# A change to a kernel

A Trainium2 kernel in Tile for eight cores. Each change is traced through the code before it is run; then its result is given, and at the end why.

## The inputs

From the reference program:

~~~python
kernel_name = 'mk_prb_d1_jaxref_r4_49d362'
~~~

The reference program's inputs, by name, type and shape, before any split over the cores:

~~~text
L0_attn_x: bfloat16 [4, 512, 512]
L0_attn_Win: bfloat16 [2048, 512]
L0_attn_Wconv: bfloat16 [1024, 1, 4]
L0_attn_bconv: bfloat16 [1024]
L0_attn_Wx: bfloat16 [160, 1024]
L0_attn_Wdt: bfloat16 [1024, 128]
L0_attn_bdt: bfloat16 [1024]
L0_attn_Wout: bfloat16 [512, 1024]
L0_attn_A_log: bfloat16 [1024, 16]
L0_attn_D: bfloat16 [1024]
L0_ffn_w_gating: bfloat16 [2, 512, 2048]
L0_ffn_w_linear: bfloat16 [2048, 512]
~~~

## The kernel

This version passes the check below.

~~~python
import concourse.bass as bass
import concourse.tile as tile
from concourse import mybir
from concourse.libnrt import PhysicalAddress, get_dma_mask_from_physical, logical_to_physical_core_id
from concourse.masks import make_identity
BF = mybir.dt.bfloat16
F16 = mybir.dt.float16
F32 = mybir.dt.float32
I16 = mybir.dt.int16
AF = mybir.ActivationFunctionType
ALU = mybir.AluOpType
POOL = mybir.EngineType.Pool
GROUPS = [list(range(8))]
L = 512
H = 512
NT = 4
ND = 4
N = 16
R = 128
NK = 8
EPS = 1e-5
S8 = 2.0 ** -8
RC = 1.5 * 2.0 ** 30
def input_shard_spec():
    b = ("core_a", "core_b")
    return {
        "L0_attn_x": (b, None, None),
        "L0_attn_Wconv": ("hbm", None, None),
        "L0_attn_bconv": ("hbm",),
        "L0_attn_Wx": (None, "hbm"),
        "L0_attn_Wdt": ("hbm", None),
        "L0_attn_bdt": ("hbm",),
        "L0_attn_Wout": (None, "hbm"),
        "L0_attn_A_log": ("hbm", None),
        "L0_attn_D": ("hbm",),
        "L0_ffn_w_gating": (None, None, "hbm"),
        "L0_ffn_w_linear": ("hbm", None),
    }
def _pair_send(tc, cc, dst, src_of_rank, sem):
    for arm in tc.SwitchCoreId([POOL]):
        lg = arm.logical
        me = lg % 8
        peer = lg - me + (me ^ 1)
        pp = logical_to_physical_core_id(peer, arm.node_id_4, trn_type="TRN2")
        pa = PhysicalAddress.from_phys(pp)
        mask = get_dma_mask_from_physical(arm.pa.phys, pp)
        cc.remote_dma(dst, src_of_rank(me), remote_sem=sem, pid=pa.pnc,
                      routing_id=arm.pa.rid, dma_engine_mask=mask)
def kernel(tc: tile.TileContext, ins: dict, outs: list) -> None:
    nc = tc.nc
    x_d, Win_d = ins["L0_attn_x"], ins["L0_attn_Win"]
    out_d = outs[0]
    half = nc.sync.partition_id() % 2
    vhalf = nc.vector.partition_id() % 2
    with (
        tc.sbuf_pool(name="sb", bufs=1) as sb,
        tc.sbuf_pool(name="wk", bufs=2) as wk,
        tc.psum_pool(name="ps", bufs=2) as ps,
    ):
        x = sb.tile([128, NT, H], BF, name="x")
        nc.sync.dma_start(out=x[:], in_=x_d[0].rearrange("(t p) h -> p t h", p=128))
        win = sb.tile([128, 8, H], BF, name="win", tag="s1")
        nc.sync.dma_start(out=win[:, 0:4, :], in_=Win_d[bass.ds(half * 512, 512), :].rearrange("(t p) h -> p t h", p=128))
        wcv = sb.tile([128, ND, 4], BF, name="wcv")
        nc.gpsimd.dma_start(out=wcv[:], in_=ins["L0_attn_Wconv"][:, :, :].rearrange("(t p) o k -> p t (o k)", p=128))
        smal = sb.tile([128, 3, ND], BF, name="smal")
        for i, k in enumerate(("L0_attn_bconv", "L0_attn_bdt", "L0_attn_D")):
            nc.gpsimd.dma_start(out=smal[:, i, :], in_=ins[k][:].rearrange("(t p) -> p t", p=128))
        alog = sb.tile([128, ND, N], BF, name="alog")
        nc.gpsimd.dma_start(out=alog[:], in_=ins["L0_attn_A_log"][:, :].rearrange("(t p) n -> p t n", p=128))
        wx = sb.tile([128, H], BF, name="wx")
        wx2 = sb.tile([32, H], BF, name="wx2")
        nc.scalar.dma_start(out=wx[:], in_=ins["L0_attn_Wx"][0:128, :])
        nc.scalar.dma_start(out=wx2[:], in_=ins["L0_attn_Wx"][128:160, :])
        nc.sync.dma_start(out=win[:, 4:8, :], in_=Win_d[bass.ds(half * 512 + 1024, 512), :].rearrange("(t p) h -> p t h", p=128))
        wdt = sb.tile([128, ND, R], BF, name="wdt")
        nc.scalar.dma_start(out=wdt[:], in_=ins["L0_attn_Wdt"][:, :].rearrange("(t p) r -> p t r", p=128))
        wg = sb.tile([128, 2, 4, 1024], BF, name="wg", tag="big")
        for g in range(2):
            nc.sync.dma_start(out=wg[:, g], in_=ins["L0_ffn_w_gating"][g].rearrange("(k p) f -> p k f", p=128))
        wl = sb.tile([128, NK, H], BF, name="wl")
        nc.sync.dma_start(out=wl[:], in_=ins["L0_ffn_w_linear"][:, :].rearrange("(k p) f -> p k f", p=128))
        wo = sb.tile([128, 4, H], BF, name="wo")
        nc.sync.dma_start(out=wo[:], in_=ins["L0_attn_Wout"][:, :].rearrange("(k p) f -> p k f", p=128))
        idb = sb.tile([128, 128], BF, name="idb")
        make_identity(nc, idb[:])
        idh = sb.tile([128, 128], F16, name="idh")
        nc.vector.tensor_copy(idh[:], idb[:])
        sm = sb.tile([128, 3, ND], F32, name="sm")
        nc.vector.tensor_copy(sm[:], smal[:])
        st = sb.tile([128, NT, 6], F32, name="st")
        mv = sb.tile([128, NT, 2], F32, name="mv")
        rs = sb.tile([128, NT], F32, name="rs")
        rs8 = sb.tile([128, NT], F32, name="rs8")
        for t in range(NT):
            nc.vector.bn_stats(st[:, t, :], x[:, t, :])
            nc.vector.bn_aggr(mv[:, t, :], st[:, t, :])
        nc.vector.tensor_scalar(rs[:], mv[:, :, 1], EPS, None, ALU.add)
        nc.scalar.activation(rs[:], rs[:], AF.Sqrt)
        nc.vector.reciprocal(rs[:], rs[:])
        nc.vector.tensor_scalar(rs8[:], rs[:], S8, None, ALU.mult)
        xn = sb.tile([128, NT, H], BF, name="xn", tag="s3")
        xq = sb.tile([128, NT, H], F16, name="xq", tag="s4")
        for t in range(NT):
            nc.vector.tensor_scalar(xn[:, t, :], x[:, t, :], mv[:, t, 0:1], rs[:, t:t + 1], ALU.subtract, ALU.mult)
        for t in range(NT):
            nc.vector.tensor_scalar(xq[:, t, :], x[:, t, :], mv[:, t, 0:1], rs8[:, t:t + 1], ALU.subtract, ALU.mult)
        def qround(ap):
            v = ap.bitcast(I16)
            nc.vector.tensor_scalar(v, v, RC, RC, ALU.add, ALU.subtract)
        qround(xq[:])
        def transp(dst, srcs, ident, dt, eng):
            p = ps.tile([128, 512], dt, name="tp", tag="tp")
            w = 0
            for s in srcs:
                rows = s.shape[0]
                nc.tensor.transpose(p[:, w:w + rows], s, ident[:rows, :rows])
                w += rows
            if eng == "v":
                nc.vector.tensor_copy(dst, p[:, :w])
            else:
                nc.scalar.copy(dst, p[:, :w])
        winT = sb.tile([128, 4, 1024], BF, name="winT", tag="s2")
        xnT = sb.tile([128, 4, L], BF, name="xnT")
        for k in range(4):
            transp(winT[:, k, 0:512], [win[:, e, k * 128:(k + 1) * 128] for e in range(4)], idb, BF, "s")
        for k in range(4):
            transp(xnT[:, k, :], [xn[:, t, k * 128:(k + 1) * 128] for t in range(NT)], idb, BF, "v")
        dgc = sb.tile([128, ND, 4, 128], BF, name="dgc")
        wcf = sb.tile([128, ND, 4], F32, name="wcf")
        nc.gpsimd.tensor_copy(wcf[:], wcv[:])
        for d in range(ND):
            for k in range(4):
                nc.vector.tensor_scalar(dgc[:, d, k, :], idb[:], wcf[:, d, k:k + 1], None, ALU.mult)
        dgD = sb.tile([128, ND, 128], BF, name="dgD")
        for d in range(ND):
            nc.vector.tensor_scalar(dgD[:, d, :], idb[:], sm[:, 2, d:d + 1], None, ALU.mult)
        hsp = sb.tile([128, ND, L + 4], BF, name="hsp")
        nc.gpsimd.memset(hsp[:, :, 0:4], 0.0)
        u = sb.tile([128, ND, L], BF, name="u")
        for d in range(ND):
            p = ps.tile([128, L], F32, name="mm", tag="mm", bufs=4)
            for k in range(4):
                nc.tensor.matmul(p[:], winT[:, k, d * 128:(d + 1) * 128], xnT[:, k, :], start=(k == 0), stop=(k == 3))
            nc.scalar.copy(hsp[:, d, 4:], p[:])
        for d in range(ND):
            p = ps.tile([128, L], F32, name="mm", tag="mm", bufs=4)
            for k in range(4):
                nc.tensor.matmul(p[:], dgc[:, d, k, :], hsp[:, d, 1 + k:1 + k + L], start=(k == 0), stop=(k == 3))
            nc.scalar.activation(u[:, d, :], p[:], AF.Silu, bias=sm[:, 0, d:d + 1])
        wxT = sb.tile([128, ND, 160], BF, name="wxT")
        for d in range(ND):
            transp(wxT[:, d, :], [wx[:, d * 128:(d + 1) * 128], wx2[:, d * 128:(d + 1) * 128]], idb, BF, "v")
        wdtT = sb.tile([128, 512], BF, name="wdtT")
        transp(wdtT[:], [wdt[:, d, :] for d in range(ND)], idb, BF, "v")
        xp = sb.tile([128, 2, L], BF, name="xp")
        xr = sb.tile([128, 2, L], BF, name="xr")
        nc.gpsimd.memset(xp[:, 1, :], 0.0)
        p = ps.tile([128, L], F32, name="mm", tag="mm", bufs=4)
        for d in range(ND):
            nc.tensor.matmul(p[:], wxT[:, d, 0:128], u[:, d, :], start=(d == 0), stop=(d == 3))
        nc.vector.tensor_copy(xp[:, 0, :], p[:])
        p = ps.tile([128, L], F32, name="mm", tag="mm", bufs=4)
        for d in range(ND):
            nc.tensor.matmul(p[:32, :], wxT[:, d, 128:160], u[:, d, :], start=(d == 0), stop=(d == 3))
        nc.vector.tensor_copy(xp[0:32, 1, :], p[:32, :])
        with tc.collective(replica_groups=GROUPS, shared_outs=[xr[:]], sems=1, alternate_barrier_sems=True) as cc:
            _pair_send(tc, cc, xr[:], lambda r: xp[:], cc.sems[0])
            cc.wait_inc(cc.sems[0], 16, acquire=[xr[:]])
        for k in range(4):
            transp(winT[:, k, 512:1024], [win[:, 4 + e, k * 128:(k + 1) * 128] for e in range(4)], idb, BF, "v")
        sg = sb.tile([128, ND, L], BF, name="sg")
        for d in range(ND):
            p = ps.tile([128, L], F32, name="mm", tag="mm", bufs=4)
            for k in range(4):
                nc.tensor.matmul(p[:], winT[:, k, 512 + d * 128:512 + (d + 1) * 128], xnT[:, k, :], start=(k == 0), stop=(k == 3))
            nc.scalar.activation(sg[:, d, :], p[:], AF.Silu)
        xqT = sb.tile([128, 4, L], F16, name="xqT")
        for k in range(4):
            transp(xqT[:, k, :], [xq[:, t, k * 128:(k + 1) * 128] for t in range(NT)], idh, F16, "v")
        wgq = wg[:].bitcast(F16)
        for g in range(2):
            nc.vector.tensor_scalar(wgq[:, g], wg[:, g], S8, None, ALU.mult)
            qround(wg[:, g])
        wlq = wl[:].bitcast(F16)
        nc.vector.tensor_scalar(wlq, wl[:], S8, None, ALU.mult)
        qround(wl[:])
        act = sb.tile([128, NK, L], F16, name="act")
        for j in range(NK):
            pg = ps.tile([128, L], F32, name="mm", tag="mm", bufs=4)
            for k in range(4):
                nc.tensor.matmul(pg[:], wgq[:, 0, k, j * 128:(j + 1) * 128], xqT[:, k, :], start=(k == 0), stop=(k == 3))
            pu = ps.tile([128, L], F32, name="mm", tag="mm", bufs=4)
            for k in range(4):
                nc.tensor.matmul(pu[:], wgq[:, 1, k, j * 128:(j + 1) * 128], xqT[:, k, :], start=(k == 0), stop=(k == 3))
            g = wk.tile([128, L], BF, name="g")
            nc.scalar.activation(g[:], pg[:], AF.Gelu_apprx_tanh, scale=65536.0)
            nc.vector.scalar_tensor_tensor(act[:, j, :], pu[:], 256.0, g[:], ALU.mult, ALU.mult)
            qround(act[:, j, :])
        dtin = sb.tile([128, L], BF, name="dtin")
        nc.vector.tensor_add(dtin[:], xp[:, 0, :], xr[:, 0, :])
        bc = sb.tile([32, L], BF, name="bc")
        nc.vector.tensor_add(bc[:], xp[0:32, 1, :], xr[0:32, 1, :])
        bcb = sb.tile([128, 32, L], BF, name="bcb")
        for n0 in (0, 16, 8, 24):
            flat = wk.tile([1, 8, L], BF, name="flat", tag="dA")
            nc.sync.dma_start(out=flat[:], in_=bc[n0:n0 + 8, :])
            nc.gpsimd.partition_broadcast(bcb[:, n0:n0 + 8, :], flat[:])
        dt = sb.tile([128, ND, L], F32, name="dt", tag="s1")
        du = sb.tile([128, ND, L], BF, name="du", tag="s3")
        for d in range(ND):
            p = ps.tile([128, L], F32, name="mm", tag="mm", bufs=4)
            nc.tensor.matmul(p[:], wdtT[:, d * 128:(d + 1) * 128], dtin[:], start=True, stop=True)
            nc.scalar.activation(dt[:, d, :], p[:], AF.Softplus, bias=sm[:, 1, d:d + 1])
            nc.vector.tensor_mul(du[:, d, :], dt[:, d, :], u[:, d, :])
        aneg = sb.tile([128, ND, N], F32, name="aneg")
        nc.scalar.activation(aneg[:], alog[:], AF.Exp)
        nc.vector.tensor_scalar(aneg[:], aneg[:], -1.0, None, ALU.mult)
        woT = sb.tile([128, ND, H], BF, name="woT")
        for d in range(ND):
            transp(woT[:, d, :], [wo[:, k, d * 128:(d + 1) * 128] for k in range(4)], idb, BF, "v")
        ffo = sb.tile([128, NT, H], F32, name="ffo", tag="s2")
        for t in range(NT):
            p = ps.tile([128, L], F32, name="mm", tag="mm", bufs=4)
            for j in range(NK):
                nc.tensor.matmul(p[:], act[:, j, t * 128:(t + 1) * 128], wlq[:, j, :], start=(j == 0), stop=(j == NK - 1))
            nc.vector.tensor_scalar(ffo[:, t, :], p[:], 65536.0, None, ALU.mult)
            nc.vector.scalar_tensor_tensor(ffo[:, t, :], x[:, t, :], 0.5, ffo[:, t, :], ALU.mult, ALU.add)
        yg = sb.tile([128, ND, L], BF, name="yg", tag="s4")
        G = 4
        for d in range(ND):
            py = ps.tile([128, L], F32, name="y", tag="y")
            nc.tensor.matmul(py[:], dgD[:, d, :], u[:, d, :], start=True, stop=False)
            for n0 in range(0, N, G):
                dA = wk.tile([128, G, L], F32, name="dA")
                for j in range(G):
                    nc.scalar.activation(dA[:, j, :], dt[:, d, :], AF.Exp, scale=aneg[:, d, n0 + j:n0 + j + 1])
                nc.gpsimd.memset(dA[:, :, 0:1], 0.0)
                db = wk.tile([128, G, L], BF, name="db")
                nc.vector.tensor_mul(db[:], bcb[:, n0:n0 + G, :], du[:, d, :].unsqueeze(1).to_broadcast([128, G, L]))
                hh = wk.tile([128, G, L], BF, name="hh")
                nc.vector.tensor_tensor_scan(hh[:].rearrange("p g l -> p (g l)"), dA[:].rearrange("p g l -> p (g l)"),
                                             db[:].rearrange("p g l -> p (g l)"), 0.0, ALU.mult, ALU.add)
                hc = wk.tile([128, G, L], BF, name="hc")
                nc.vector.tensor_mul(hc[:], hh[:], bcb[:, 16 + n0:16 + n0 + G, :])
                for j in range(G):
                    nc.tensor.matmul(py[:], idb[:], hc[:, j, :], start=False, stop=(n0 + j == N - 1))
            nc.vector.tensor_mul(yg[:, d, :], py[:], sg[:, d, :])
        part = sb.tile([128, NT, H], BF, name="part")
        for t in range(NT):
            p = ps.tile([128, L], F32, name="mm", tag="mm", bufs=4)
            for d in range(ND):
                nc.tensor.matmul(p[:], yg[:, d, t * 128:(t + 1) * 128], woT[:, d, :], start=(d == 0), stop=(d == ND - 1))
            nc.vector.tensor_add(part[:, t, :], p[:], ffo[:, t, :])
        prt = sb.tile([128, 2, H], BF, name="prt")
        with tc.collective(replica_groups=GROUPS, shared_outs=[prt[:]], sems=1, alternate_barrier_sems=True) as cc:
            _pair_send(tc, cc, prt[:], lambda r: part[:, 2 * (1 - r % 2):2 * (1 - r % 2) + 2, :], cc.sems[0])
            cc.wait_inc(cc.sems[0], 16, acquire=[prt[:]])
        fin = sb.tile([128, 2, H], BF, name="fin")
        nc.vector.tensor_add(fin[:], prt[:], part[:, bass.ds(vhalf * 2, 2), :])
        every = sb.tile([128, 8, 2 * H], BF, name="every", tag="big")
        with tc.collective(replica_groups=GROUPS, shared_outs=[every[:]], sems=1, alternate_barrier_sems=True) as cc:
            cc.remote_dma_broadcast_einops(every[:], fin[:].rearrange("p t h -> p (t h)"), remote_sem=cc.sems[0], repeat="R p f -> S p R f")
            cc.wait_inc(cc.sems[0], 16, acquire=[every[:]])
        for r in range(8):
            eng = nc.sync if r % 2 == 0 else nc.scalar
            eng.dma_start(
                out=out_d[r // 2, (r % 2) * 256:(r % 2) * 256 + 256, :].rearrange("(t p) h -> p t h", p=128),
                in_=every[:, r, :].rearrange("p (t h) -> p t h", t=2))
~~~

## The check

Each version is built for the chip and then run in the instruction-level simulator with its race detector on. The run must end, and the outputs must be finite and agree with the reference within bounds. A version can fail by a data race, a semaphore race, a deadlock, NaN or inf, wrong values, a read of memory that it has not written, or a refusal by the build. The simulator fills memory that was never written with NaN and refuses most reads of bytes that still belong to an earlier tile. Tile gives a tile its slot at its first write; tiles of one tag take their slots in the order in which the code first writes them, while other ready work may be reordered; a deadlock over slots is found when the kernel is built.

## Change 1, to the kernel above

~~~diff
--- before.py
+++ after.py
@@ -10,6 +10,7 @@
 AF = mybir.ActivationFunctionType
 ALU = mybir.AluOpType
 POOL = mybir.EngineType.Pool
+ORDERED = {mybir.EngineType.PE, mybir.EngineType.Activation, mybir.EngineType.DVE}
 GROUPS = [list(range(8))]
 L = 512
 H = 512
@@ -21,6 +22,7 @@
 EPS = 1e-5
 S8 = 2.0 ** -8
 RC = 1.5 * 2.0 ** 30
+XC = 512 + 64 + 512
 def input_shard_spec():
     b = ("core_a", "core_b")
     return {
@@ -36,45 +38,48 @@
         "L0_ffn_w_gating": (None, None, "hbm"),
         "L0_ffn_w_linear": ("hbm", None),
     }
-def _pair_send(tc, cc, dst, src_of_rank, sem):
-    for arm in tc.SwitchCoreId([POOL]):
-        lg = arm.logical
-        me = lg % 8
-        peer = lg - me + (me ^ 1)
-        pp = logical_to_physical_core_id(peer, arm.node_id_4, trn_type="TRN2")
-        pa = PhysicalAddress.from_phys(pp)
-        mask = get_dma_mask_from_physical(arm.pa.phys, pp)
-        cc.remote_dma(dst, src_of_rank(me), remote_sem=sem, pid=pa.pnc,
-                      routing_id=arm.pa.rid, dma_engine_mask=mask)
+def _send(arm, cc, dst, src, peer_rank, sem):
+    lg = arm.logical
+    pp = logical_to_physical_core_id(lg - lg % 8 + peer_rank, arm.node_id_4, trn_type="TRN2")
+    pa = PhysicalAddress.from_phys(pp)
+    mask = get_dma_mask_from_physical(arm.pa.phys, pp)
+    cc.remote_dma(dst, src, remote_sem=sem, pid=pa.pnc, routing_id=arm.pa.rid, dma_engine_mask=mask)
+    return bin(mask).count("1")
 def kernel(tc: tile.TileContext, ins: dict, outs: list) -> None:
     nc = tc.nc
     x_d, Win_d = ins["L0_attn_x"], ins["L0_attn_Win"]
     out_d = outs[0]
+    pid = nc.partition_id()
     half = nc.sync.partition_id() % 2
     vhalf = nc.vector.partition_id() % 2
     with (
         tc.sbuf_pool(name="sb", bufs=1) as sb,
         tc.sbuf_pool(name="wk", bufs=2) as wk,
+        tc.tile_pool(name="dr", bufs=1, space=bass.MemoryType.DRAM) as dr,
         tc.psum_pool(name="ps", bufs=2) as ps,
+        tc.manual_schedule(engines=ORDERED),
     ):
+        V, S, P, T = nc.vector, nc.scalar, nc.gpsimd, nc.tensor
         x = sb.tile([128, NT, H], BF, name="x")
-        nc.sync.dma_start(out=x[:], in_=x_d[0].rearrange("(t p) h -> p t h", p=128))
+        for h in range(2):
+            nc.sync.dma_start(out=x[:, 2 * h:2 * h + 2], in_=x_d[0, 256 * h:256 * h + 256].rearrange("(t p) h -> p t h", p=128))
         win = sb.tile([128, 8, H], BF, name="win", tag="s1")
         nc.sync.dma_start(out=win[:, 0:4, :], in_=Win_d[bass.ds(half * 512, 512), :].rearrange("(t p) h -> p t h", p=128))
         wcv = sb.tile([128, ND, 4], BF, name="wcv")
-        nc.gpsimd.dma_start(out=wcv[:], in_=ins["L0_attn_Wconv"][:, :, :].rearrange("(t p) o k -> p t (o k)", p=128))
+        S.dma_start(out=wcv[:], in_=ins["L0_attn_Wconv"][:, :, :].rearrange("(t p) o k -> p t (o k)", p=128))
         smal = sb.tile([128, 3, ND], BF, name="smal")
-        for i, k in enumerate(("L0_attn_bconv", "L0_attn_bdt", "L0_attn_D")):
-            nc.gpsimd.dma_start(out=smal[:, i, :], in_=ins[k][:].rearrange("(t p) -> p t", p=128))
-        alog = sb.tile([128, ND, N], BF, name="alog")
-        nc.gpsimd.dma_start(out=alog[:], in_=ins["L0_attn_A_log"][:, :].rearrange("(t p) n -> p t n", p=128))
+        S.dma_start(out=smal[:, 0, :], in_=ins["L0_attn_bconv"][:].rearrange("(t p) -> p t", p=128))
         wx = sb.tile([128, H], BF, name="wx")
         wx2 = sb.tile([32, H], BF, name="wx2")
-        nc.scalar.dma_start(out=wx[:], in_=ins["L0_attn_Wx"][0:128, :])
-        nc.scalar.dma_start(out=wx2[:], in_=ins["L0_attn_Wx"][128:160, :])
+        S.dma_start(out=wx[:], in_=ins["L0_attn_Wx"][0:128, :])
+        S.dma_start(out=wx2[:], in_=ins["L0_attn_Wx"][128:160, :])
         nc.sync.dma_start(out=win[:, 4:8, :], in_=Win_d[bass.ds(half * 512 + 1024, 512), :].rearrange("(t p) h -> p t h", p=128))
         wdt = sb.tile([128, ND, R], BF, name="wdt")
-        nc.scalar.dma_start(out=wdt[:], in_=ins["L0_attn_Wdt"][:, :].rearrange("(t p) r -> p t r", p=128))
+        nc.sync.dma_start(out=wdt[:], in_=ins["L0_attn_Wdt"][:, :].rearrange("(t p) r -> p t r", p=128))
+        alog = sb.tile([128, ND, N], BF, name="alog")
+        nc.sync.dma_start(out=alog[:], in_=ins["L0_attn_A_log"][:, :].rearrange("(t p) n -> p t n", p=128))
+        for i, k in ((1, "L0_attn_bdt"), (2, "L0_attn_D")):
+            nc.sync.dma_start(out=smal[:, i, :], in_=ins[k][:].rearrange("(t p) -> p t", p=128))
         wg = sb.tile([128, 2, 4, 1024], BF, name="wg", tag="big")
         for g in range(2):
             nc.sync.dma_start(out=wg[:, g], in_=ins["L0_ffn_w_gating"][g].rearrange("(k p) f -> p k f", p=128))
@@ -85,185 +90,326 @@
         idb = sb.tile([128, 128], BF, name="idb")
         make_identity(nc, idb[:])
         idh = sb.tile([128, 128], F16, name="idh")
-        nc.vector.tensor_copy(idh[:], idb[:])
+        P.tensor_copy(idh[:], idb[:])
+        idx = sb.tile([128, 128], BF, name="idx")
+        P.tensor_scalar(idx[:], idb[:], 2.0 ** -17, None, ALU.mult)
+        hsp = sb.tile([128, ND, L + 4], BF, name="hsp", tag="s5")
+        P.memset(hsp[:, :, 0:4], 0.0)
+        xp = sb.tile([128, XC], BF, name="xp")
+        xr = sb.tile([128, XC], BF, name="xr")
+        P.memset(xp[:, 576:XC], 0.0)
+        wcf = sb.tile([128, ND, 4], F32, name="wcf")
         sm = sb.tile([128, 3, ND], F32, name="sm")
-        nc.vector.tensor_copy(sm[:], smal[:])
+        dgc = sb.tile([128, ND, 4, 128], BF, name="dgc")
+        dgD = sb.tile([128, ND, 128], BF, name="dgD")
+        P.tensor_copy(wcf[:], wcv[:])
+        for d in range(ND):
+            for k in range(4):
+                P.tensor_scalar(dgc[:, d, k, :], idb[:], wcf[:, d, k:k + 1], None, ALU.mult)
+        P.tensor_copy(sm[:], smal[:])
+        for d in range(ND):
+            P.tensor_scalar(dgD[:, d, :], idb[:], sm[:, 2, d:d + 1], None, ALU.mult)
+        NDA = 6
+        dAs = [sb.tile([128, 2, L], F32, name=f"dA{i}") for i in range(NDA)]
+        for t_ in dAs:
+            P.memset(t_[:, :, 0:1], 0.0)
+        warm = sb.tile([128, 1], F32, name="warm")
+        P.memset(warm[:], 1.0)
+        S.activation(warm[:], warm[:], AF.Sqrt)
+        def pst(tag, dt=F32, cols=L):
+            return ps.tile([128, cols], dt, name=tag, tag=tag)
+        def transp(dst, srcs, ident, dt, eng, tag):
+            p = pst(tag, dt)
+            w = 0
+            for s in srcs:
+                rows = s.shape[0]
+                T.transpose(p[:, w:w + rows], s, ident[:rows, :rows])
+                w += rows
+            src = p[:, :w]
+            if len(dst.shape) == 3:
+                src = src.rearrange("p (k t) -> p k t", k=dst.shape[1])
+            if eng == "v":
+                V.tensor_copy(dst, src)
+            else:
+                S.copy(dst, src)
+        def qround(ap):
+            v = ap.bitcast(I16)
+            V.tensor_scalar(v, v, RC, RC, ALU.add, ALU.subtract)
+        winT = sb.tile([128, 4, 1024], BF, name="winT")
+        xnT = sb.tile([128, 4, L], BF, name="xnT")
+        xqT = sb.tile([128, 4, L], F16, name="xqT")
         st = sb.tile([128, NT, 6], F32, name="st")
         mv = sb.tile([128, NT, 2], F32, name="mv")
         rs = sb.tile([128, NT], F32, name="rs")
         rs8 = sb.tile([128, NT], F32, name="rs8")
-        for t in range(NT):
-            nc.vector.bn_stats(st[:, t, :], x[:, t, :])
-            nc.vector.bn_aggr(mv[:, t, :], st[:, t, :])
-        nc.vector.tensor_scalar(rs[:], mv[:, :, 1], EPS, None, ALU.add)
-        nc.scalar.activation(rs[:], rs[:], AF.Sqrt)
-        nc.vector.reciprocal(rs[:], rs[:])
-        nc.vector.tensor_scalar(rs8[:], rs[:], S8, None, ALU.mult)
         xn = sb.tile([128, NT, H], BF, name="xn", tag="s3")
         xq = sb.tile([128, NT, H], F16, name="xq", tag="s4")
         for t in range(NT):
-            nc.vector.tensor_scalar(xn[:, t, :], x[:, t, :], mv[:, t, 0:1], rs[:, t:t + 1], ALU.subtract, ALU.mult)
-        for t in range(NT):
-            nc.vector.tensor_scalar(xq[:, t, :], x[:, t, :], mv[:, t, 0:1], rs8[:, t:t + 1], ALU.subtract, ALU.mult)
-        def qround(ap):
-            v = ap.bitcast(I16)
-            nc.vector.tensor_scalar(v, v, RC, RC, ALU.add, ALU.subtract)
+            V.bn_stats(st[:, t, :], x[:, t, :])
+            V.bn_aggr(mv[:, t, :], st[:, t, :])
+            if t % 2 == 1:
+                h = slice(t - 1, t + 1)
+                V.tensor_scalar(rs[:, h], mv[:, h, 1], EPS, None, ALU.add)
+                S.activation(rs[:, h], rs[:, h], AF.Sqrt)
+        for k in range(4):
+            transp(winT[:, k, 0:512], [win[:, e, k * 128:(k + 1) * 128] for e in range(4)], idb, BF, "s", "mm")
+        for h in (slice(0, 2), slice(2, 4)):
+            V.reciprocal(rs[:, h], rs[:, h])
+            for t in range(h.start, h.stop):
+                V.tensor_scalar(xn[:, t, :], x[:, t, :], mv[:, t, 0:1], rs[:, t:t + 1], ALU.subtract, ALU.mult)
+        for t in range(NT):
+            transp(xnT[:, :, t * 128:(t + 1) * 128], [xn[:, t, k * 128:(k + 1) * 128] for k in range(4)], idb, BF, "sv"[t % 2], "y")
+        V.tensor_scalar(rs8[:], rs[:], S8, None, ALU.mult)
+        for t in range(NT):
+            V.tensor_scalar(xq[:, t, :], x[:, t, :], mv[:, t, 0:1], rs8[:, t:t + 1], ALU.subtract, ALU.mult)
         qround(xq[:])
-        def transp(dst, srcs, ident, dt, eng):
-            p = ps.tile([128, 512], dt, name="tp", tag="tp")
-            w = 0
-            for s in srcs:
-                rows = s.shape[0]
-                nc.tensor.transpose(p[:, w:w + rows], s, ident[:rows, :rows])
-                w += rows
-            if eng == "v":
-                nc.vector.tensor_copy(dst, p[:, :w])
+        u = sb.tile([128, ND, L], BF, name="u")
+        wxT = sb.tile([128, ND, 160], BF, name="wxT")
+        wdtT = sb.tile([128, 512], BF, name="wdtT")
+        def hs(d):
+            p = pst("mm")
+            for k in range(4):
+                T.matmul(p[:], winT[:, k, d * 128:(d + 1) * 128], xnT[:, k, :], start=(k == 0), stop=(k == 3))
+            S.copy(hsp[:, d, 4:], p[:])
+        def conv(d):
+            p = pst("y")
+            for k in range(4):
+                T.matmul(p[:], dgc[:, d, k, :], hsp[:, d, 1 + k:1 + k + L], start=(k == 0), stop=(k == 3))
+            return p
+        def silu(d, p):
+            S.activation(u[:, d, :], p[:], AF.Silu, bias=sm[:, 0, d:d + 1])
+        hs(0)
+        hs(1)
+        pc = [conv(0)]
+        hs(2)
+        pc.append(conv(1))
+        hs(3)
+        silu(0, pc[0])
+        silu(1, pc[1])
+        for d in (0, 1):
+            transp(wxT[:, d, :], [wx[:, d * 128:(d + 1) * 128], wx2[:, d * 128:(d + 1) * 128]], idb, BF, "v", "mm")
+        pc.append(conv(2))
+        silu(2, pc[2])
+        for d in (2, 3):
+            transp(wxT[:, d, :], [wx[:, d * 128:(d + 1) * 128], wx2[:, d * 128:(d + 1) * 128]], idb, BF, "v", "mm")
+        pc.append(conv(3))
+        silu(3, pc[3])
+        for k in range(4):
+            transp(winT[:, k, 512:1024], [win[:, 4 + e, k * 128:(k + 1) * 128] for e in range(4)], idb, BF, "v", "mm")
+        pa = ps.tile([128, 2, L], F32, name="db", tag="db")
+        pb = ps.tile([128, 2, L], F32, name="db", tag="db")
+        for d in range(ND):
+            T.matmul(pa[:, 0, :], wxT[:, d, 0:128], u[:, d, :], start=(d == 0), stop=(d == 3))
+        for d in range(ND):
+            T.matmul(pa[0:16, 1, :], wxT[:, d, 144:160], u[:, d, :], start=(d == 0), stop=(d == 3))
+        for t in range(NT):
+            for d in range(ND):
+                T.matmul(pb[:, 0, t * 16:(t + 1) * 16], u[:, d, t * 128:(t + 1) * 128], wxT[:, d, 128:144], start=(d == 0), stop=(d == 3))
+        V.tensor_copy(xp[:, 0:512], pa[:, 0, :])
+        S.copy(xp[0:16, 576:XC], pa[0:16, 1, :])
+        V.tensor_copy(xp[:, 512:576], pb[:, 0, 0:64])
+        with tc.collective(replica_groups=GROUPS, shared_outs=[xr[:]], sems=1, alternate_barrier_sems=True) as cc:
+            for arm in tc.SwitchCoreId([POOL]):
+                _send(arm, cc, xr[:], xp[:], (arm.logical % 8) ^ 1, cc.sems[0])
+            cc.wait_inc(cc.sems[0], 16, acquire=[xr[:]], expected_ns=2000)
+        sg = sb.tile([128, ND, L], BF, name="sg")
+        for d in range(ND):
+            p = pst("mm")
+            for k in range(4):
+                T.matmul(p[:], winT[:, k, 512 + d * 128:512 + (d + 1) * 128], xnT[:, k, :], start=(k == 0), stop=(k == 3))
+            S.activation(sg[:, d, :], p[:], AF.Silu)
+        transp(wdtT[:], [wdt[:, d, :] for d in range(ND)], idb, BF, "v", "y")
+        dtin = sb.tile([128, L], BF, name="dtin")
+        V.tensor_add(dtin[:], xp[:, 0:512], xr[:, 0:512])
+        bt = sb.tile([128, NT, N], F32, name="bt")
+        V.tensor_add(bt[:], xp[:, 512:576].rearrange("p (t n) -> p t n", t=NT), xr[:, 512:576].rearrange("p (t n) -> p t n", t=NT))
+        ct = sb.tile([16, L], BF, name="ct")
+        V.tensor_add(ct[:], xp[0:16, 576:XC], xr[0:16, 576:XC])
+        cdr = dr.tile([16, L], BF, name="cdr")
+        nc.sync.dma_start(out=cdr[:], in_=ct[:])
+        cb = sb.tile([128, N, L], BF, name="cb")
+        for n0 in range(0, N, 4):
+            nc.sync.dma_start(out=cb[:, n0:n0 + 4, :], in_=cdr[n0:n0 + 4, :].unsqueeze(0).to_broadcast([128, 4, L]))
+        dg = sb.tile([128, NT, N, 128], BF, name="dg")
+        for t in range(NT):
+            P.affine_select(dg[:, t, 8:16, :], bt[:, t, 8:16].unsqueeze(2).to_broadcast([128, 8, 128]), [[0, 8], [1, 128]],
+                            ALU.is_equal, 0.0, base=0, channel_multiplier=-1)
+        dt = sb.tile([128, ND, L], F32, name="dt", tag="s1")
+        du = sb.tile([128, ND, L], BF, name="du")
+        duT = sb.tile([128, NT, ND, 128], BF, name="duT")
+        for d in range(ND):
+            p = pst("mm" if d < 2 else "y")
+            T.matmul(p[:], wdtT[:, d * 128:(d + 1) * 128], dtin[:], start=True, stop=True)
+            S.activation(dt[:, d, :], p[:], AF.Softplus, bias=sm[:, 1, d:d + 1])
+            if d == 0:
+                for n in range(0, 4):
+                    for t in range(NT):
+                        V.tensor_scalar(dg[:, t, n, :], idb[:], bt[:, t, n:n + 1], None, ALU.mult)
+            V.tensor_mul(du[:, d, :], dt[:, d, :], u[:, d, :])
+        aneg = sb.tile([128, ND, N], F32, name="aneg")
+        S.activation(aneg[:], alog[:], AF.Exp)
+        P.tensor_scalar(aneg[:], aneg[:], -1.0, None, ALU.mult)
+        for n in range(4, 8):
+            for t in range(NT):
+                V.tensor_scalar(dg[:, t, n, :], idb[:], bt[:, t, n:n + 1], None, ALU.mult)
+        wgq = wg[:].bitcast(F16)
+        wlq = wl[:].bitcast(F16)
+        act = sb.tile([128, NK, L], F16, name="act")
+        gl = sb.tile([128, NK, L], BF, name="gl")
+        woT = sb.tile([128, ND, H], BF, name="woT")
+        ffo = sb.tile([128, NT, H], BF, name="ffo", tag="s4")
+        yg = sb.tile([128, ND, L], BF, name="yg", tag="s5")
+        part = sb.tile([128, NT, H], BF, name="part", tag="s3")
+        def f_gate(j):
+            p = pst("mm")
+            for k in range(4):
+                T.matmul(p[:], wgq[:, 0, k, j * 128:(j + 1) * 128], xqT[:, k, :], start=(k == 0), stop=(k == 3))
+            S.activation(gl[:, j, :], p[:], AF.Gelu_apprx_tanh, scale=65536.0)
+        def f_up(j):
+            p = pst("mm")
+            for k in range(4):
+                T.matmul(p[:], wgq[:, 1, k, j * 128:(j + 1) * 128], xqT[:, k, :], start=(k == 0), stop=(k == 3))
+            V.scalar_tensor_tensor(act[:, j, :], p[:], 256.0, gl[:, j, :], ALU.mult, ALU.mult)
+            if j % 4 == 3:
+                qround(act[:, j - 3:j + 1, :])
+        fd = {}
+        def f_down(t, q):
+            if q == 0:
+                fd[t] = pst("mm")
+                T.matmul(fd[t][:], idx[:], x[:, t, :], start=True, stop=False)
+            for j in range(4 * q, 4 * q + 4):
+                T.matmul(fd[t][:], act[:, j, t * 128:(t + 1) * 128], wlq[:, j, :], start=False, stop=(j == NK - 1))
+            if q == 1:
+                S.mul(ffo[:, t, :], fd[t][:], 65536.0)
+        def f_xq(t):
+            transp(xqT[:, :, t * 128:(t + 1) * 128], [xq[:, t, k * 128:(k + 1) * 128] for k in range(4)], idh, F16, "s", "mm")
+        def f_wo(d):
+            transp(woT[:, d, :], [wo[:, k, d * 128:(d + 1) * 128] for k in range(4)], idb, BF, "s", "mm")
+        def f_o3(t):
+            p = pst("mm")
+            T.matmul(p[:], idb[:], ffo[:, t, :], start=True, stop=False)
+            for d in range(3):
+                T.matmul(p[:], yg[:, d, t * 128:(t + 1) * 128], woT[:, d, :], start=False, stop=(d == 2))
+            S.copy(ffo[:, t, :], p[:])
+        NG = ND * N // 2
+        dbp, hhs, py = {}, {}, {}
+        def g_db(i):
+            d, n0 = i // 8, (i % 8) * 2
+            if i % 8 == 0:
+                p = pst("y", BF)
+                for t in range(NT):
+                    T.transpose(p[:, t * 128:(t + 1) * 128], du[:, d, t * 128:(t + 1) * 128], idb[:])
+                S.copy(duT[:, :, d, :], p[:].rearrange("p (t e) -> p t e", t=NT))
+            dbp[i] = ps.tile([128, 2, L], F32, name="db", tag="db")
+            for j in range(2):
+                for t in range(NT):
+                    T.matmul(dbp[i][:, j, t * 128:(t + 1) * 128], duT[:, t, d, :], dg[:, t, n0 + j, :], start=True, stop=True)
+        def g_exp(i):
+            d, n0 = i // 8, (i % 8) * 2
+            for j in range(2):
+                S.activation(dAs[i % NDA][:, j, 1:], dt[:, d, 1:], AF.Exp, scale=aneg[:, d, n0 + j:n0 + j + 1])
+        def g_scan(i):
+            d, n0 = i // 8, (i % 8) * 2
+            q = i // 2
+            if i % 2 == 0:
+                hhs[q] = wk.tile([128, 4, L], BF, name="hh")
+            h = hhs[q][:, 2 * (i % 2):2 * (i % 2) + 2, :]
+            V.tensor_tensor_scan(h.rearrange("p g l -> p (g l)"), dAs[i % NDA][:].rearrange("p g l -> p (g l)"),
+                                 dbp[i][:].rearrange("p g l -> p (g l)"), 0.0, ALU.mult, ALU.add)
+        def g_y(q, eng, parts=1):
+            d, n0 = q // 4, (q % 4) * 4
+            if q % 4 == 0:
+                py[d] = pst("y")
+                T.matmul(py[d][:], dgD[:, d, :], u[:, d, :], start=True, stop=False)
+            hc = wk.tile([128, 4, L], BF, name="hc")
+            w = 4 // parts
+            for a in range(parts):
+                sl = slice(a * w, a * w + w)
+                eng.tensor_mul(hc[:, sl, :], hhs[q][:, sl, :], cb[:, n0 + a * w:n0 + a * w + w, :])
+                for j in range(a * w, a * w + w):
+                    T.matmul(py[d][:], idb[:], hc[:, j, :], start=False, stop=(n0 + j == N - 1))
+            if q % 4 == 3:
+                V.tensor_mul(yg[:, d, :], py[d][:], sg[:, d, :])
+        units = {}
+        def put(i, f, *a):
+            units.setdefault(i, []).append((f, a))
+        def quant_g(g):
+            V.tensor_scalar(wgq[:, g], wg[:, g], S8, None, ALU.mult)
+            qround(wg[:, g])
+        def quant_l():
+            V.tensor_scalar(wlq, wl[:], S8, None, ALU.mult)
+            qround(wl[:])
+        for t in range(NT):
+            f_xq(t)
+        quant_g(0)
+        for j in range(NK):
+            put(3 + j // 4, f_gate, j)
+        put(3, quant_g, 1)
+        put(4, quant_l)
+        for j in range(NK):
+            put(5 + j, f_up, j)
+        for t in range(NT):
+            for q in range(2):
+                put(14 + 2 * t + q, f_down, t, q)
+        for d in range(ND):
+            put(22 + d // 2, f_wo, d)
+        for t in range(NT):
+            put(27 + t // 2, f_o3, t)
+        LOOK = 5
+        for i in range(LOOK):
+            if i < 3:
+                g_exp(i)
+        g_db(0)
+        g_db(1)
+        nexp = 3
+        for i in range(NG):
+            g_scan(i)
+            if i + 2 < NG:
+                g_db(i + 2)
+            for f, a in units.get(i, ()):
+                f(*a)
+            while nexp < NG and nexp <= i + LOOK and not (i == 3):
+                g_exp(nexp)
+                nexp += 1
+            if i >= 3 and i % 2 == 1:
+                g_y((i - 3) // 2, P)
+        g_y(NG // 2 - 1, V, 2)
+        po = []
+        for t in range(NT):
+            if t % 2 == 0:
+                pt = ps.tile([128, 2, L], F32, name="db", tag="db")
+            po.append(pt[:, t % 2, :])
+            T.matmul(po[t], idb[:], ffo[:, t, :], start=True, stop=False)
+            T.matmul(po[t], yg[:, 3, t * 128:(t + 1) * 128], woT[:, 3, :], start=False, stop=True)
+            if t % 2 == 0:
+                S.copy(part[:, t, :], po[t])
             else:
-                nc.scalar.copy(dst, p[:, :w])
-        winT = sb.tile([128, 4, 1024], BF, name="winT", tag="s2")
-        xnT = sb.tile([128, 4, L], BF, name="xnT")
-        for k in range(4):
-            transp(winT[:, k, 0:512], [win[:, e, k * 128:(k + 1) * 128] for e in range(4)], idb, BF, "s")
-        for k in range(4):
-            transp(xnT[:, k, :], [xn[:, t, k * 128:(k + 1) * 128] for t in range(NT)], idb, BF, "v")
-        dgc = sb.tile([128, ND, 4, 128], BF, name="dgc")
-        wcf = sb.tile([128, ND, 4], F32, name="wcf")
-        nc.gpsimd.tensor_copy(wcf[:], wcv[:])
-        for d in range(ND):
-            for k in range(4):
-                nc.vector.tensor_scalar(dgc[:, d, k, :], idb[:], wcf[:, d, k:k + 1], None, ALU.mult)
-        dgD = sb.tile([128, ND, 128], BF, name="dgD")
-        for d in range(ND):
-            nc.vector.tensor_scalar(dgD[:, d, :], idb[:], sm[:, 2, d:d + 1], None, ALU.mult)
-        hsp = sb.tile([128, ND, L + 4], BF, name="hsp")
-        nc.gpsimd.memset(hsp[:, :, 0:4], 0.0)
-        u = sb.tile([128, ND, L], BF, name="u")
-        for d in range(ND):
-            p = ps.tile([128, L], F32, name="mm", tag="mm", bufs=4)
-            for k in range(4):
-                nc.tensor.matmul(p[:], winT[:, k, d * 128:(d + 1) * 128], xnT[:, k, :], start=(k == 0), stop=(k == 3))
-            nc.scalar.copy(hsp[:, d, 4:], p[:])
-        for d in range(ND):
-            p = ps.tile([128, L], F32, name="mm", tag="mm", bufs=4)
-            for k in range(4):
-                nc.tensor.matmul(p[:], dgc[:, d, k, :], hsp[:, d, 1 + k:1 + k + L], start=(k == 0), stop=(k == 3))
-            nc.scalar.activation(u[:, d, :], p[:], AF.Silu, bias=sm[:, 0, d:d + 1])
-        wxT = sb.tile([128, ND, 160], BF, name="wxT")
-        for d in range(ND):
-            transp(wxT[:, d, :], [wx[:, d * 128:(d + 1) * 128], wx2[:, d * 128:(d + 1) * 128]], idb, BF, "v")
-        wdtT = sb.tile([128, 512], BF, name="wdtT")
-        transp(wdtT[:], [wdt[:, d, :] for d in range(ND)], idb, BF, "v")
-        xp = sb.tile([128, 2, L], BF, name="xp")
-        xr = sb.tile([128, 2, L], BF, name="xr")
-        nc.gpsimd.memset(xp[:, 1, :], 0.0)
-        p = ps.tile([128, L], F32, name="mm", tag="mm", bufs=4)
-        for d in range(ND):
-            nc.tensor.matmul(p[:], wxT[:, d, 0:128], u[:, d, :], start=(d == 0), stop=(d == 3))
-        nc.vector.tensor_copy(xp[:, 0, :], p[:])
-        p = ps.tile([128, L], F32, name="mm", tag="mm", bufs=4)
-        for d in range(ND):
-            nc.tensor.matmul(p[:32, :], wxT[:, d, 128:160], u[:, d, :], start=(d == 0), stop=(d == 3))
-        nc.vector.tensor_copy(xp[0:32, 1, :], p[:32, :])
-        with tc.collective(replica_groups=GROUPS, shared_outs=[xr[:]], sems=1, alternate_barrier_sems=True) as cc:
-            _pair_send(tc, cc, xr[:], lambda r: xp[:], cc.sems[0])
-            cc.wait_inc(cc.sems[0], 16, acquire=[xr[:]])
-        for k in range(4):
-            transp(winT[:, k, 512:1024], [win[:, 4 + e, k * 128:(k + 1) * 128] for e in range(4)], idb, BF, "v")
-        sg = sb.tile([128, ND, L], BF, name="sg")
-        for d in range(ND):
-            p = ps.tile([128, L], F32, name="mm", tag="mm", bufs=4)
-            for k in range(4):
-                nc.tensor.matmul(p[:], winT[:, k, 512 + d * 128:512 + (d + 1) * 128], xnT[:, k, :], start=(k == 0), stop=(k == 3))
-            nc.scalar.activation(sg[:, d, :], p[:], AF.Silu)
-        xqT = sb.tile([128, 4, L], F16, name="xqT")
-        for k in range(4):
-            transp(xqT[:, k, :], [xq[:, t, k * 128:(k + 1) * 128] for t in range(NT)], idh, F16, "v")
-        wgq = wg[:].bitcast(F16)
-        for g in range(2):
-            nc.vector.tensor_scalar(wgq[:, g], wg[:, g], S8, None, ALU.mult)
-            qround(wg[:, g])
-        wlq = wl[:].bitcast(F16)
-        nc.vector.tensor_scalar(wlq, wl[:], S8, None, ALU.mult)
-        qround(wl[:])
-        act = sb.tile([128, NK, L], F16, name="act")
-        for j in range(NK):
-            pg = ps.tile([128, L], F32, name="mm", tag="mm", bufs=4)
-            for k in range(4):
-                nc.tensor.matmul(pg[:], wgq[:, 0, k, j * 128:(j + 1) * 128], xqT[:, k, :], start=(k == 0), stop=(k == 3))
-            pu = ps.tile([128, L], F32, name="mm", tag="mm", bufs=4)
-            for k in range(4):
-                nc.tensor.matmul(pu[:], wgq[:, 1, k, j * 128:(j + 1) * 128], xqT[:, k, :], start=(k == 0), stop=(k == 3))
-            g = wk.tile([128, L], BF, name="g")
-            nc.scalar.activation(g[:], pg[:], AF.Gelu_apprx_tanh, scale=65536.0)
-            nc.vector.scalar_tensor_tensor(act[:, j, :], pu[:], 256.0, g[:], ALU.mult, ALU.mult)
-            qround(act[:, j, :])
-        dtin = sb.tile([128, L], BF, name="dtin")
-        nc.vector.tensor_add(dtin[:], xp[:, 0, :], xr[:, 0, :])
-        bc = sb.tile([32, L], BF, name="bc")
-        nc.vector.tensor_add(bc[:], xp[0:32, 1, :], xr[0:32, 1, :])
-        bcb = sb.tile([128, 32, L], BF, name="bcb")
-        for n0 in (0, 16, 8, 24):
-            flat = wk.tile([1, 8, L], BF, name="flat", tag="dA")
-            nc.sync.dma_start(out=flat[:], in_=bc[n0:n0 + 8, :])
-            nc.gpsimd.partition_broadcast(bcb[:, n0:n0 + 8, :], flat[:])
-        dt = sb.tile([128, ND, L], F32, name="dt", tag="s1")
-        du = sb.tile([128, ND, L], BF, name="du", tag="s3")
-        for d in range(ND):
-            p = ps.tile([128, L], F32, name="mm", tag="mm", bufs=4)
-            nc.tensor.matmul(p[:], wdtT[:, d * 128:(d + 1) * 128], dtin[:], start=True, stop=True)
-            nc.scalar.activation(dt[:, d, :], p[:], AF.Softplus, bias=sm[:, 1, d:d + 1])
-            nc.vector.tensor_mul(du[:, d, :], dt[:, d, :], u[:, d, :])
-        aneg = sb.tile([128, ND, N], F32, name="aneg")
-        nc.scalar.activation(aneg[:], alog[:], AF.Exp)
-        nc.vector.tensor_scalar(aneg[:], aneg[:], -1.0, None, ALU.mult)
-        woT = sb.tile([128, ND, H], BF, name="woT")
-        for d in range(ND):
-            transp(woT[:, d, :], [wo[:, k, d * 128:(d + 1) * 128] for k in range(4)], idb, BF, "v")
-        ffo = sb.tile([128, NT, H], F32, name="ffo", tag="s2")
-        for t in range(NT):
-            p = ps.tile([128, L], F32, name="mm", tag="mm", bufs=4)
-            for j in range(NK):
-                nc.tensor.matmul(p[:], act[:, j, t * 128:(t + 1) * 128], wlq[:, j, :], start=(j == 0), stop=(j == NK - 1))
-            nc.vector.tensor_scalar(ffo[:, t, :], p[:], 65536.0, None, ALU.mult)
-            nc.vector.scalar_tensor_tensor(ffo[:, t, :], x[:, t, :], 0.5, ffo[:, t, :], ALU.mult, ALU.add)
-        yg = sb.tile([128, ND, L], BF, name="yg", tag="s4")
-        G = 4
-        for d in range(ND):
-            py = ps.tile([128, L], F32, name="y", tag="y")
-            nc.tensor.matmul(py[:], dgD[:, d, :], u[:, d, :], start=True, stop=False)
-            for n0 in range(0, N, G):
-                dA = wk.tile([128, G, L], F32, name="dA")
-                for j in range(G):
-                    nc.scalar.activation(dA[:, j, :], dt[:, d, :], AF.Exp, scale=aneg[:, d, n0 + j:n0 + j + 1])
-                nc.gpsimd.memset(dA[:, :, 0:1], 0.0)
-                db = wk.tile([128, G, L], BF, name="db")
-                nc.vector.tensor_mul(db[:], bcb[:, n0:n0 + G, :], du[:, d, :].unsqueeze(1).to_broadcast([128, G, L]))
-                hh = wk.tile([128, G, L], BF, name="hh")
-                nc.vector.tensor_tensor_scan(hh[:].rearrange("p g l -> p (g l)"), dA[:].rearrange("p g l -> p (g l)"),
-                                             db[:].rearrange("p g l -> p (g l)"), 0.0, ALU.mult, ALU.add)
-                hc = wk.tile([128, G, L], BF, name="hc")
-                nc.vector.tensor_mul(hc[:], hh[:], bcb[:, 16 + n0:16 + n0 + G, :])
-                for j in range(G):
-                    nc.tensor.matmul(py[:], idb[:], hc[:, j, :], start=False, stop=(n0 + j == N - 1))
-            nc.vector.tensor_mul(yg[:, d, :], py[:], sg[:, d, :])
-        part = sb.tile([128, NT, H], BF, name="part")
-        for t in range(NT):
-            p = ps.tile([128, L], F32, name="mm", tag="mm", bufs=4)
-            for d in range(ND):
-                nc.tensor.matmul(p[:], yg[:, d, t * 128:(t + 1) * 128], woT[:, d, :], start=(d == 0), stop=(d == ND - 1))
-            nc.vector.tensor_add(part[:, t, :], p[:], ffo[:, t, :])
+                V.tensor_copy(part[:, t, :], po[t])
         prt = sb.tile([128, 2, H], BF, name="prt")
         with tc.collective(replica_groups=GROUPS, shared_outs=[prt[:]], sems=1, alternate_barrier_sems=True) as cc:
-            _pair_send(tc, cc, prt[:], lambda r: part[:, 2 * (1 - r % 2):2 * (1 - r % 2) + 2, :], cc.sems[0])
+            for arm in tc.SwitchCoreId([POOL]):
+                o = 2 * (1 - arm.logical % 2)
+                _send(arm, cc, prt[:], part[:, o:o + 2, :], (arm.logical % 8) ^ 1, cc.sems[0])
             cc.wait_inc(cc.sems[0], 16, acquire=[prt[:]])
-        fin = sb.tile([128, 2, H], BF, name="fin")
-        nc.vector.tensor_add(fin[:], prt[:], part[:, bass.ds(vhalf * 2, 2), :])
+        fin = sb.tile([128, 2 * H], BF, name="fin")
+        V.tensor_add(fin[:].rearrange("p (t h) -> p t h", t=2), prt[:], part[:, bass.ds(vhalf * 2, 2), :])
         every = sb.tile([128, 8, 2 * H], BF, name="every", tag="big")
         with tc.collective(replica_groups=GROUPS, shared_outs=[every[:]], sems=1, alternate_barrier_sems=True) as cc:
-            cc.remote_dma_broadcast_einops(every[:], fin[:].rearrange("p t h -> p (t h)"), remote_sem=cc.sems[0], repeat="R p f -> S p R f")
-            cc.wait_inc(cc.sems[0], 16, acquire=[every[:]])
-        for r in range(8):
-            eng = nc.sync if r % 2 == 0 else nc.scalar
-            eng.dma_start(
-                out=out_d[r // 2, (r % 2) * 256:(r % 2) * 256 + 256, :].rearrange("(t p) h -> p t h", p=128),
-                in_=every[:, r, :].rearrange("p (t h) -> p t h", t=2))
+            for arm in tc.SwitchCoreId([POOL]):
+                me = arm.logical % 8
+                if me == 0:
+                    tot = 0
+                    for r in range(1, 8):
+                        pr = logical_to_physical_core_id(arm.logical + r, arm.node_id_4, trn_type="TRN2")
+                        tot += bin(get_dma_mask_from_physical(pr, arm.pa.phys)).count("1")
+                    cc.wait_entry_barrier(synchronizes=[every[:]])
+                    cc.wait_inc(cc.sems[0], tot, acquire=[every[:]])
+                else:
+                    _send(arm, cc, every[:, me, :], fin[:], 0, cc.sems[0])
+        with tc.If(pid == 0):
+            for r in range(8):
+                eng = nc.sync if r % 2 == 0 else nc.scalar
+                src = fin[:] if r == 0 else every[:, r, :]
+                eng.dma_start(
+                    out=out_d[r // 2, (r % 2) * 256:(r % 2) * 256 + 256, :].rearrange("(t p) h -> p t h", p=128),
+                    in_=src.rearrange("p (t h) -> p t h", t=2))
~~~

### Trace

1. Hunks in order.
- Header: `ORDERED` (PE, Activation, DVE), `XC` = 1088, and `_send` in place of `_pair_send`.
- Pools: DRAM pool `dr`; `manual_schedule`. Loads: x in two halves, small loads moved to the scalar and sync queues.
- Setup: `idx` = 2^-17 identity, `dgc`/`dgD`/`sm` moved to gpsimd, six persistent `dAs`.
- Front end: PSUM tags become `mm`, `y`, `db`. B is produced token-major, C goes through DRAM `cdr` into `cb`.
- Middle: `dg` holds diagonals of B; `g_*` and `f_*` are interleaved through `units`.
- Tail: `po` on `db`; the last collective becomes a gather to core 0; stores sit under `tc.If(pid == 0)`.

2. PSUM space. `mm` and `y` are one bank each, two slots: 4 banks. `db` is `[128, 2, L]` F32 = 4096 bytes = 2 banks, two slots: 4 banks. The total is exactly 8.

3. SBUF per partition.
- Inputs x, s1, wg, wl, wo and small loads: about 44,200. Identities, hsp, xp, xr, wcf, sm, dgc, dgD: to about 58,700. `dAs` 6×4096: about 83,300.
- winT, xnT, xqT, statistics, s3, s4, u: about 112,100. wxT through ct: about 120,800. cb and dg 16,384 each: about 153,600.
- du, duT, aneg, act, gl, woT, prt, fin: about 186,600. `wk` hh and hc, 2×4096 each: about 203,000.
The Trainium skill's SBUF page gives about 208 KiB usable, 212,992 bytes, so nearly 10 KiB remains for padding.

4. Can fixed order on three engines deadlock? It can if a slot's new tile is written before an old reader in program order.
- Front: `conv(0)`, `conv(1)` fill both `y` slots; `silu(0)`, `silu(1)` come before `conv(2)`. `hs` evicts each `mm` at once.
- `fd[t]` opens at unit 14+2t and closes at 15+2t; no other `mm` tile is requested between.
- `y` in the loop: duT0, py0 at i=3, duT1 from `g_db(8)` at i=6, py1 at i=11. py0 ends with q=3 at i=9, before py1. Later rounds repeat: duT2 i=14, py2 i=19, duT3 i=22, py3 i=27.
- `db`: tiles 0 and 1 first; tile i+2 is written after `g_scan(i)`. At the tail, the two `pt` tiles follow scans 30 and 31.
Every slot wait points backward.

5. Can `hh` be overwritten early? `hhs[q]` starts at i=2q; its slot's predecessor q-2 is read in `g_y` at i=2(q-2)+3=2q-1. That precedes it, and Tile adds the gpsimd wait.

6. `dAs`: does an exponential overwrite an unread buffer, or arrive late? After `g_scan(0)`, exps 3 to 5 are issued; at i=1, exp 6 reuses buffer 0 after scan 0. At i=3 the loop is skipped with nexp=8; at i=4 exps 8 and 9 follow. Scan 4 needs only exp 4. The last, exp 31, is issued at i=26. Column 0 is zeroed by the memset and exponentials write only `1:`, so each scan row resets.

7. Unit order. Gates run at i=3,4; `quant_g(1)` at 3 and `quant_l` at 4 precede `f_up(0)` at 5. `f_up(7)` is at 12 with its `qround`, before `f_down` at 14. `f_wo` is at 22,23. `f_o3` at 27,28 reads yg 0..2; yg[2] is written in `g_y(11)` at i=25. yg[3] ends in the final `g_y(15, V, 2)` before `po`.

8. Tag reuse. `dt` (8192) takes s1 after win's last transpose; `yg` takes s5 at i=9 after conv; `ffo` takes s4 at i=15 after `f_xq`; `part` takes s3 after xn. `every` takes `big` after wg's last matmul at i=12. Closed by order.

9. Accumulation bits. `pb[:, 0, t*16:...]` opens four groups in one bank, but each finishes its four d before the next opens; a cleared bit leaves finished data. `pa[0:16, 1, :]` has its own bank. `dbp` quarters are single matmuls. `py[d]` opens with `dgD` and has the bank alone. These satisfy the has_written rules in the Trainium skill's PSUM page.

10. Arithmetic. `dg` is I·B per token block, so `duT.T @ dg` gives du[e,tok]·B[tok]. `affine_select` tests j−p == 0 and fills 0 elsewhere, the same diagonal for n 8..15, while V writes 0..7. C rows 144:160 reach `ct`, `cdr`, `cb` with tracked dependencies. The residual is x·2^-17·65536 = 0.5x, as before. `ffo` becomes bf16 with a few extra roundings, small beside a bf16 `part`.

11. Operand legality. Scan has one PSUM input, `dbp`, over two banks; dA and hh are in SBUF. Gpsimd operations (`dgc`, `affine_select`, `hc`) touch only SBUF. BF and F16 matmuls both accumulate into FP32. Transposes write tiles of the input dtype.

12. Unwritten reads. `xp[:, 576:]` is memset on all partitions, then `[0:16]` is overwritten by the scalar copy, so the whole send is defined. `sm` is copied whole after three `smal` loads; all slices are written. On core 0 `every[:, 0]` is never written, but `src = fin[:] if r == 0` avoids it.

13. Last gather. Core 0 has no send, so it calls `wait_entry_barrier(synchronizes=[every[:]])`; the others send to distinct slots `every[:, me, :]`. Is `tot` equal to the arrivals? It sums popcounts of masks (sender, core 0), the same argument order as `_send`. Whether `remote_dma` adds one per masked engine is not printed. The pair send's wait of 16 fits a 16-engine mask but does not prove other masks. The old broadcast's 16 for many senders does not prove it either.

14. Output. Only pid 0 now stores `out_d`; earlier every core stored all of it. Whether the check reads other cores' outputs is not printed. This stays a risk, as does whether the builder accepts a wait in only one arm.

15. Weighing: no printed line yields a race, a slot cycle, a bad operand or a wrong product. The riskiest new access is the core-0 read of `every`, closed by `cc.wait_inc(cc.sems[0], tot, acquire=[every[:]])` if increments follow the mask. A pass is forecast, with doubt concentrated in steps 13 and 14.

Verdict before the run: it passes the check (chance of passing: 71 in 100).

### Result

The version passed the check.

## Why change 1 passed

A near version read memory that it had not written, or went out of bounds:

~~~text
concourse.bass_interp.WorkerFailure: Worker process crashed during simulation: 2 (exit code 1), 3 (exit code 1), 4 (exit code 1), 5 (exit code 1), 6 (exit code 1), 7 (exit code 1), 8 (exit code 1)
Worker 2 raised RuntimeError: Attempt to read data for sbuf tensor every_2307 (id: 96) accessed memory that's potentially conflicting with
- wg_131 (line 82, id: 14)
(The other workers' errors are in this exception's `raised`, and on stderr.)
~~~

From that version to this one:

~~~diff
--- before.py
+++ after.py
@@ -50,4 +50,5 @@
     x_d, Win_d = ins["L0_attn_x"], ins["L0_attn_Win"]
     out_d = outs[0]
+    pid = nc.partition_id()
     half = nc.sync.partition_id() % 2
     vhalf = nc.vector.partition_id() % 2
@@ -406,8 +407,9 @@
                 else:
                     _send(arm, cc, every[:, me, :], fin[:], 0, cc.sems[0])
-        for r in range(8):
-            eng = nc.sync if r % 2 == 0 else nc.scalar
-            src = fin[:] if r == 0 else every[:, r, :]
-            eng.dma_start(
-                out=out_d[r // 2, (r % 2) * 256:(r % 2) * 256 + 256, :].rearrange("(t p) h -> p t h", p=128),
-                in_=src.rearrange("p (t h) -> p t h", t=2))
+        with tc.If(pid == 0):
+            for r in range(8):
+                eng = nc.sync if r % 2 == 0 else nc.scalar
+                src = fin[:] if r == 0 else every[:, r, :]
+                eng.dma_start(
+                    out=out_d[r // 2, (r % 2) * 256:(r % 2) * 256 + 256, :].rearrange("(t p) h -> p t h", p=128),
+                    in_=src.rearrange("p (t h) -> p t h", t=2))
~~~

The place most easily broken is the end, where `every` takes tag `big` from `wg`. In the last collective only core 0's arm announces a count: `cc.wait_inc(cc.sems[0], tot, acquire=[every[:]])`. The other arms only `_send` their `fin[:]` to rank 0, so on cores 1 to 7 nothing ever writes `every`; its bytes there still hold `wg`.

`with tc.If(pid == 0):` keeps this right: only the core that received the slices reads `every[:, r, :]`, and for its own slot it takes `fin[:]`, since `every[:, 0, :]` is never sent.

The near version differs by that guard and `pid`. Without it all eight cores ran the stores, and the simulator reported a read of `every_2307` "potentially conflicting with" `wg_131` on worker 2; the crash list names seven workers, 2 to 8, likely the seven non-receiving cores.

The rule comes from the message and the check's text: most reads of bytes that still belong to an earlier tile are refused. The wait declaration does not help there: it makes the declaring core's later reads wait, and does not put data in a core that receives none.

The trace in hindsight. The forecast was right. Steps 12 to 14 hold the deciding place, but only half is seen. Step 12 closes `every[:, 0]` through `fin[:]` on core 0; step 14 quotes "Only pid 0 now stores" as a doubt about outputs and never says that cores 1 to 7 hold no data in `every`, which is what the guard protects. Step 8's "Closed by order" covers the slot's reuse, not that read.

Step 13 rested on unseen behaviour of `remote_dma`, and step 14 on the builder and the check; the pass settles both for the simulator: `tot` is met, a wait in one arm is accepted, stores from one core suffice. Step 3's sum was not fully recounted here; the build accepted the space. Chip behaviour: not run.

To carry over. When a broadcast becomes a gather to one core, check that every later read of the gathered tile, and of its unsent own slot, runs only where data arrives, above all if the tile reuses another's slot.
